# A change to a kernel

A Trainium2 kernel in raw Bass. Each change is traced through the code before it is run; then its result is given, and at the end why.

## The inputs

The reference program's inputs, by name, type and shape:

~~~text
x: float32 [1250, 768]
src: int32 [20000]
dst: int32 [20000]
edge_type_8: int32 [20000]
edge_weight: float32 [20000]
L0_gnn_W1: float32 [768, 2048]
L0_gnn_att_src1: float32 [4, 512]
L0_gnn_att_dst1: float32 [4, 512]
L0_gnn_b1: float32 [2048]
L0_gnn_W2: float32 [2048, 768]
L0_gnn_att_src2: float32 [1, 768]
L0_gnn_att_dst2: float32 [1, 768]
L0_gnn_b2: float32 [768]
L1_gnn_W1: float32 [8, 768, 768]
L1_gnn_root1: float32 [768, 768]
L1_gnn_b1: float32 [768]
L1_gnn_W2: float32 [8, 768, 768]
L1_gnn_root2: float32 [768, 768]
L1_gnn_b2: float32 [768]
L2_gnn_Wd: float32 [768, 24]
L2_gnn_bd: float32 [24]
L2_gnn_Wu: float32 [24, 768]
L2_gnn_bu: float32 [768]
L2_gnn_W1: float32 [768, 256]
L2_gnn_b1: float32 [256]
L2_gnn_W2: float32 [256, 768]
L2_gnn_b2: float32 [768]
L3_gnn_W: float32 [64, 64]
L3_gnn_attn_l: float32 [1, 12, 64]
L3_gnn_attn_r: float32 [1, 12, 64]
L3_gnn_W_res: float32 [64, 64]
~~~

## The kernel

This version passes the check below. Parts that the changes do not touch are left out, as marked.

~~~python
from contextlib import ExitStack
import concourse.bass as bass
from concourse import mybir
F32 = mybir.dt.float32
BF16 = mybir.dt.bfloat16
F16 = mybir.dt.float16
I32 = mybir.dt.int32
ALU = mybir.AluOpType
ACT = mybir.ActivationFunctionType
AX_X = mybir.AxisListType.X
P = 125
NEVER = 30000.0
class Chain:
    def __init__(self, eng, done):
        self.eng, self.done, self.base, self.k = eng, done, 0, 0
    def mark(self, ins):
        ins.then_inc(self.done, 1)
        self.k += 1
    def wait(self):
        self.eng.wait_ge(self.done, self.base + self.k)
    def __call__(self, ins):
        self.mark(ins)
        self.wait()
    def loop(self, i, per):
        self.before = self.base + self.k
        self.base, self.k = self.before + i * per, 0
    def end(self, trips, per):
        assert self.k == per, f"{self.k} signals an iteration, not {per}"
        self.base, self.k = self.before + trips * per, 0
def build(nc, a, out):
    N, D = a["x"].shape
    E, = a["src"].shape
    NT = N // P
    KD = D // 128
    HD = D // 2
    GT = 5
    ET = -(-E // 128)
    EP = ET + GT
    NG = -(-ET // GT)
    R = a["L1_gnn_W1"].shape[0]
    FULL = E // 128
    TAIL = E - FULL * 128
    ROWS1 = ET - 128
    assert TAIL and GT * NG <= EP
    CW = [417, 417, 416]
    CO = [0, 417, 834]
# ... lines 47 to 49 left out
    BOT = a["L2_gnn_Wd"].shape[1]
    G2 = a["L2_gnn_W1"].shape[1]
    KG2 = G2 // 128
    PRE = 4
    SLOPE = 0.2
    ABSENT = -1e30
    FLOOR = -1e29
    TINY = 1e-16
    EPS = 1e-5
    PARTS = [(0, 4), (4, 4), (8, NT - 8)]
    with ExitStack() as ctx:
        def sb(name, shape, dt=F32):
            return ctx.enter_context(nc.sbuf_tensor(name, shape, dt))
        def sem(name):
            return ctx.enter_context(nc.semaphore(name))
        def dram(name, shape, dt=F32):
            return nc.dram_tensor(name, shape, dt).ap()
        bank = [ctx.enter_context(nc.psum_tensor(f"bank{i}", [128, 512], F32)) for i in range(8)]
# ... lines 68 to 75 left out
        DST, SRC, TYP, EW, REL_W, TMP = range(6)
# ... lines 77 to 84 left out
        stats = sb("stats", [P, NT, 2, 6])
        moments = sb("moments", [P, NT, 2])
        rstd = sb("rstd", [P, NT])
        node = N // P * D
        fixed = 2 * node + KD * N
        REST = 26300
        arena = sb("arena", [128, fixed + REST])
        def cut(at, *shape, dt=F32, parts=128):
            n = 1
            for k in shape:
                n *= k
            if dt in (BF16, F16):
                n //= 2
            v = arena[0:parts, at:at + n]
            if dt != F32:
                v = v.bitcast(dt)
            names = "abcd"[:len(shape)]
            if len(shape) > 1:
                v = v.rearrange(f"p ({' '.join(names)}) -> p {' '.join(names)}", **dict(zip(names, shape)))
            return v
        node_a = cut(0, NT, D, parts=P)
        node_b = cut(node, NT, D, parts=P)
        xT = cut(2 * node, KD, N)
        rest = fixed
        lncount = cut(rest, NT, N, parts=P)
        at = rest + NT * N
# ... lines 111 to 125 left out
        at = rest + NT * N
# ... lines 127 to 154 left out
        mx = sb("mx", [P, 4])
        neg_mx = sb("neg_mx", [P, 4])
        den = sb("den", [P, 4])
        rden = sb("rden", [P, 4])
        al_s = sb("al_s", [P, NT])
        al_d = sb("al_d", [P, NT])
        w_rel = cut(rest, 2, KD, D)
        at = rest + 2 * KD * D
        gathered = cut(at, GT, D)
        pick = cut(at + GT * D, GT, P + 3)[:, :, 0:P]
        y_stage = cut(at + GT * (D + 128), 4, D, parts=P)
        bias_row = cut(at + GT * (D + 128) + 4 * D, D, parts=P)
        assert at + GT * (D + 128) + 5 * D <= rest + REST
        wd = cut(rest, KD, BOT)
        wu = cut(rest + 256, D, parts=BOT)
        bd_col = cut(rest + 256 + D, 1, parts=BOT)
        bu_row = cut(rest + 260 + D, D, parts=P)
        tT = cut(rest + 260 + 2 * D, N, parts=BOT)
        gw1 = cut(rest + 260 + 2 * D + N, KD, G2)
        gb1_row = cut(rest + 260 + 2 * D + N + KD * G2, G2, parts=P)
        gcn_at = rest + 260 + 2 * D + N + KD * G2 + G2
        assert gcn_at <= rest + 2 * KD * D
        gw2 = cut(rest, KG2, D)
        zT = cut(rest + KG2 * D, KG2, N)
        gb2_row = cut(rest + KG2 * D + KG2 * N, D, parts=P)
        at += GT * (D + 128) + 5 * D
        xs = cut(at, NT, G2, parts=P)
        assert at + NT * G2 <= rest + REST, at + NT * G2 - rest
        agg2 = cut(2 * node, NT, G2, parts=P)
        count_d = dram("count_d", [N, N])
        inv_d = dram("inv_d", [N * R, 1])
        y_d = dram("y_d", [R * N, D])
# ... lines 187 to 199 left out
        piece_made, piece_taken = sem("piece_made"), sem("piece_taken")
        score_masked, weight_made = sem("score_masked"), sem("weight_made")
        score_turned, turned_taken = sem("score_turned"), sem("turned_taken")
        agg_made, agg_taken = sem("agg_made"), sem("agg_taken")
        elu_in, elu_exp, hidden_ready = sem("elu_in"), sem("elu_exp"), sem("hidden_ready")
        hidden_turned, hT_ready, part_made, part_taken = sem("hidden_turned"), sem("hT_ready"), sem("part_made"), sem("part_taken")
        h_made, h_ready = sem("h_made"), sem("h_ready")
        diag_made, s_spread, s_row_ready = sem("diag_made"), sem("s_spread"), sem("s_row_ready")
# ... lines 208 to 211 left out
        t_made, t_taken = sem("t_made"), sem("t_taken")
        w_in_loaded, w_out_loaded = sem("w_in_loaded"), sem("w_out_loaded")
        att_loaded, b1_loaded = sem("att_loaded"), sem("b1_loaded")
        x_loaded = [sem(f"x_loaded{i}") for i in range(2)]
        x_used = sem("x_used")
        bulk_loaded = sem("bulk_loaded")
        slab_loaded = [sem(f"slab_loaded{i}") for i in range(2)]
        slab_used = sem("slab_used")
        y_made, y_staged = sem("y_made"), sem("y_staged")
        y_stored = [sem(f"y_stored{i}") for i in range(4)]
        root_made, root_taken = sem("root_made"), sem("root_taken")
        pick_ready = [sem(f"pick_ready{i}") for i in range(GT)]
        row_landed = [sem(f"row_landed{i}") for i in range(GT)]
        slot_used = [sem(f"slot_used{i}") for i in range(GT)]
        sum_made, sum_taken = sem("sum_made"), sem("sum_taken")
        mm_made, mm_taken = sem("mm_made"), sem("mm_taken")
        sqrt_in, sqrt_done = sem("sqrt_in"), sem("sqrt_done")
# ... lines 229 to 231 left out
        def spread(v, n):
            return v.partition_broadcast(n)
        def settle(eng):
            eng.sem_inc(gate, 1)
        phases = {}
        def next_phase(eng):
            n = phases[eng] = phases.get(eng, 0) + 1
            eng.drain().then_inc(phase_end, 1)
            eng.wait_ge(phase_end, 5 * n)
        def unit(u):
            return u + 1 + PRE
        counts = {}
        def tick(name, by=1):
            counts[name] = counts.get(name, 0) + by
            return counts[name]
        PIECES = [(k, c) for k in range(KD) for c in range(3)]
        def pe_turn(pe, name, src, kd):
            for k in range(kd):
                for c, (t0, nt) in enumerate(PARTS):
                    q = tick(name) - 1
                    if q >= 6:
                        pe.wait_ge(piece_taken, q - 5)
                    for t in range(nt):
                        ins = pe.transpose(bank[q % 6][:, t * P:(t + 1) * P], src[:, t0 + t, k * 128:(k + 1) * 128], ident[0:P, 0:P])
                    ins.then_inc(piece_made, 1)
        def act_turn(act, name, dst, kd):
            for k in range(kd):
                for c, (t0, nt) in enumerate(PARTS):
                    q = tick(name) - 1
                    act.wait_ge(piece_made, q + 1)
                    act.copy(dst[:, k, t0 * P:(t0 + nt) * P], bank[q % 6][:, 0:nt * P]).then_inc(piece_taken, 1)
        def dve_norm(dve, chain, t, to):
            for d in range(NT):
                for h in range(2):
                    chain.mark(dve.bn_stats(stats[:, d, h], t[:, d, h * HD:(h + 1) * HD]))
            chain.wait()
            for d in range(NT):
                chain.mark(dve.bn_aggr(moments[:, d], stats[:, d].rearrange("p a b -> p (a b)")))
            chain.wait()
            dve.tensor_scalar(rstd[:], moments[:, :, 1], EPS, None, op0=ALU.add).then_inc(sqrt_in, 1)
            dve.wait_ge(sqrt_done, tick("sqrt_dve"))
            chain(dve.reciprocal(rstd[:], rstd[:]))
            for d in range(NT):
                dve.tensor_scalar(to[:, d], t[:, d], moments[:, d, 0:1], rstd[:, d:d + 1], op0=ALU.subtract, op1=ALU.mult).then_inc(ln_done, 1)
        def act_sqrt(act, name, v):
            act.wait_ge(sqrt_in, tick(name))
            act.activation(v, v, ACT.Sqrt).then_inc(sqrt_done, 1)
# ... lines 279 to 312 left out
        def dve_units(dve, chain, uh, sc, srow, leave, late, part):
            dve.wait_ge(s_row_ready, uh + 1)
            for s in range(-1, NT + 3):
                if s + 1 < NT:
                    dve_unit_mask(dve, chain, uh * NT + (s + 1), s + 1, sc, srow)
                if 0 <= s - 2 < NT:
                    leave(uh * NT + (s - 2), s - 2)
                if late and 0 <= s - 2 < NT:
                    late(uh * NT + (s - 2), s - 2)
                if part and 0 <= s - 3:
                    part(uh * NT + (s - 3), s - 3)
        def act_ln(act, which, tmp):
            for d in range(NT):
                act.wait_ge(ln_in, which * NT + d + 1)
                act.activation(tmp[:, d % 2], tmp[:, d % 2], ACT.Ln).then_inc(ln_out, 1)
        def dve_ln(dve, chain, which, tmp):
            for d in range(NT + 1):
                if d < NT:
                    chain(dve.tensor_scalar(tmp[:, d % 2], lncount[:, d], 1.0, None, op0=ALU.max))
                    dve.tensor_scalar(lncount[:, d], lncount[:, d], 0.5, ABSENT, op0=ALU.is_lt, op1=ALU.mult).then_inc(ln_in, 1)
                if d:
                    dve.wait_ge(ln_out, which * NT + d)
                    chain(dve.tensor_tensor(lncount[:, d - 1], lncount[:, d - 1], tmp[:, (d - 1) % 2], op=ALU.add))
        def act_unit_exp(act, u, d, sc):
            act.wait_ge(score_masked, unit(u))
            act.activation(sc[:, d % 2], sc[:, d % 2], ACT.Exp, bias=neg_mx[:, d % 4:d % 4 + 1],
                           accum_out=den[:, d % 4:d % 4 + 1]).then_inc(weight_made, 1)
        def dve_unit_mask(dve, chain, u, d, sc, srow):
            dve.wait_ge(score_turned, unit(u - 2))
            chain(dve.scalar_tensor_tensor(sc[:, d % 2], srow, al_d[:, d:d + 1], s_row_low, op0=ALU.add, op1=ALU.max))
            settle(dve)
            chain(dve.tensor_tensor_reduce(out=sc[:, d % 2], in0=sc[:, d % 2], in1=lncount[:, d], scale=1.0, scalar=FLOOR,
                                           op0=ALU.add, op1=ALU.max, accum_out=mx[:, d % 4:d % 4 + 1]))
            dve.tensor_scalar(neg_mx[:, d % 4:d % 4 + 1], mx[:, d % 4:d % 4 + 1], -1.0, None, op0=ALU.mult).then_inc(score_masked, 1)
        def pe_unit_turn(pe, u, d, sc):
            pe.wait_ge(weight_made, unit(u))
            pe.wait_ge(turned_taken, unit(u - 1))
            for c, (t0, nt) in enumerate(PARTS):
                for t in range(nt):
                    ins = pe.transpose(bank[c][0:P, t * P:(t + 1) * P], sc[:, d % 2, (t0 + t) * P:(t0 + t + 1) * P], ident[0:P, 0:P])
            ins.then_inc(score_turned, 1)
        def act_unit_take(act, u, d, tsc):
            act.wait_ge(score_turned, unit(u))
            act.wait_ge(agg_made, unit(u - 2))
            for c, (t0, nt) in enumerate(PARTS):
                ins = act.copy(tsc[:, d % 2, t0:t0 + nt], bank[c][0:P, 0:nt * P].rearrange("p (t n) -> p t n", n=P))
            ins.then_inc(turned_taken, 1)
        def pe_unit_sum(pe, u, d, tsc, banks, feats):
            pe.wait_ge(turned_taken, unit(u))
            pe.wait_ge(agg_taken, unit(u - 2))
            for t in range(NT):
                for b, f in zip(banks, feats(t)):
                    w = f.shape[-1]
                    ins = pe.matmul(bank[b][0:P, 0:w], tsc[:, d % 2, t], f, start=(t == 0), stop=(t == NT - 1))
            ins.then_inc(agg_made, 1)
        def dve_unit_rden(dve, chain, u, d, add):
            dve.wait_ge(agg_made, unit(u))
            q = slice(d % 4, d % 4 + 1)
            chain(dve.tensor_scalar(rden[:, q], den[:, q], TINY, None, op0=ALU.add if add else ALU.max))
            chain(dve.reciprocal(rden[:, q], rden[:, q]))
            return rden[:, q]
        def dve_s_row(dve, uh, sd):
            for t in range(NT):
                dve.wait_ge(s_spread, unit(uh * NT + (t - 2)))
                dve.tensor_scalar(sd[:, t % 2], ident[0:P, 0:P], al_s[:, t:t + 1], None, op0=ALU.mult).then_inc(diag_made, 1)
        def pe_s_row(pe, uh, sd):
            pe.wait_ge(turned_taken, unit(uh * NT - 1))
            for t in range(NT):
                pe.wait_ge(diag_made, uh * NT + (t + 1))
                pe.matmul(bank[t // 4][0:P, (t % 4) * P:(t % 4 + 1) * P], ones[0:P, 0:P], sd[:, t % 2], start=True, stop=True).then_inc(s_spread, 1)
        def act_s_row(act, uh, srow):
            act.wait_ge(s_spread, unit(uh * NT + (NT - 1)))
            for c, (t0, nt) in enumerate(PARTS):
                v = slice(t0 * P, (t0 + nt) * P)
                act.copy(srow[:, v], bank[c][0:P, 0:nt * P])
                ins = act.activation(s_row_low[:, v], bank[c][0:P, 0:nt * P], ACT.Copy, scale=SLOPE)
            ins.then_inc(s_row_ready, 1)
        def run_of(eng, d):
            first = eng.value_load(table[0:1, d:d + 1], min_val=0, max_val=NT * NG)
            end = eng.value_load(table[0:1, d + 1:d + 2], min_val=0, max_val=NT * NG)
            return first, end
        def done_before(eng, p):
            return eng.value_load(table[0:1, NT:NT + 1], min_val=1, max_val=NT * NG) * p if p else 0
        def sum_pool(pool, p, src_d, width):
            past = done_before(pool, p)
            for d in range(NT):
                first, end = run_of(pool, d)
                with pool.Fori(first, end) as j:
                    for k in range(GT):
                        pool.wait_ge(pick_ready[k], j + past + 1)
                        settle(pool)
                        pool.indirect_dma_start(gathered[:, k, 0:width], None, src_d,
                                                bass.IndirectOffsetOnAxis(ap=idx_slot[:, k:k + 1], axis=0)).then_inc(row_landed[k], 16)
# ... lines 406 to 422 left out
        def sum_pe(pe, p, width):
            halves = [(h * HD, HD) for h in range(2)] if width == D else [(0, width)]
            past = done_before(pe, p)
            pe.wait_ge(iota_ready, 1)
            for d in range(NT):
                first, end = run_of(pe, d)
                acc = bank[2 * (d % 2):2 * (d % 2) + 2]
                q = tick("sum_pe")
                if q > 2:
                    pe.wait_ge(sum_taken, q - 2)
                for (o, w), b in zip(halves, acc):
                    pe.matmul(b[0:P, 0:w], zeros[0:1, 0:P], iota_row[0:1, 0:w], start=True, stop=False)
                with pe.Fori(first, end) as j:
                    for k in range(GT):
                        pe.wait_ge(pick_ready[k], j + past + 1)
                        pe.wait_ge(row_landed[k], (j + past + 1) * 16)
                        for (o, w), b in zip(halves, acc):
                            ins = pe.matmul(b[0:P, 0:w], pick[:, k], gathered[:, k, o:o + w], start=False, stop=False)
                        ins.then_inc(slot_used[k], 1)
                for (o, w), b in zip(halves, acc):
                    ins = pe.matmul(b[0:P, 0:w], zeros[0:1, 0:P], iota_row[0:1, 0:w], start=False, stop=True)
                ins.then_inc(sum_made, 1)
        block = ctx.enter_context(nc.Block())
        @block.sync
        def _(sp):
# ... lines 448 to 462 left out
            with sp.Fori(0, H0) as h:
                sp.wait_ge(h_made, unit(h * NT - 1))
                sp.dma_start(w_in, a["L0_gnn_W1"].rearrange("(k p) c -> p k c", p=128)[:, :, bass.ds(h * C0, C0)]).then_inc(w_in_loaded, 16)
                sp.wait_ge(agg_taken, unit(h * NT - 1))
                sp.dma_start(att_rows[:, 0], spread(a["L0_gnn_att_src1"][bass.ds(h, 1), :].rearrange("o c -> (o c)"), P)).then_inc(att_loaded, 16)
                sp.dma_start(att_rows[:, 1], spread(a["L0_gnn_att_dst1"][bass.ds(h, 1), :].rearrange("o c -> (o c)"), P)).then_inc(att_loaded, 16)
                sp.dma_start(b1_row, spread(a["L0_gnn_b1"][bass.ds(h * C0, C0)], P)).then_inc(b1_loaded, 16)
                sp.wait_ge(part_made, unit(h * NT - 1))
                sp.dma_start(w_out, a["L0_gnn_W2"][bass.ds(h * C0, C0), :].rearrange("(k p) c -> p k c", p=128)).then_inc(w_out_loaded, 16)
            next_phase(sp)
            sp.dma_start(wide_rows[:, 0], spread(a["L0_gnn_att_src2"][0, :], P)).then_inc(att_loaded, 16)
            sp.dma_start(wide_rows[:, 1], spread(a["L0_gnn_att_dst2"][0, :], P)).then_inc(att_loaded, 16)
            sp.dma_start(b2_row, spread(a["L0_gnn_b2"], P)).then_inc(b1_loaded, 16)
            for d in range(NT):
                if d >= 2:
                    sp.wait_ge(x_used, d - 1)
                sp.dma_start(x_slot[:, d % 2], a["x"][d * P:(d + 1) * P, :]).then_inc(x_loaded[d % 2], 16)
            next_phase(sp)
            for c in range(2):
                with sp.Fori(0, R // 2) as q:
                    for s in range(2):
                        for n in range(NT):
                            i = (s * NT + n) % 4
                            sp.wait_ge(y_staged, unit((c * R + q * 2 + s) * NT + n))
                            sp.dma_start(y_d[bass.ds((q * 2 + s) * N + n * P, P), :], y_stage[:, i]).then_inc(y_stored[i], 16)
                next_phase(sp)
            for v, t in ((wd, a["L2_gnn_Wd"].rearrange("(k p) c -> p k c", p=128)), (wu, a["L2_gnn_Wu"]),
                         (bd_col, a["L2_gnn_bd"].rearrange("(p o) -> p o", o=1)), (bu_row, spread(a["L2_gnn_bu"], P)),
                         (gw1, a["L2_gnn_W1"].rearrange("(k p) c -> p k c", p=128)), (gb1_row, spread(a["L2_gnn_b1"], P))):
                sp.dma_start(v, t).then_inc(bulk_loaded, 16)
            for c in range(2):
# ... lines 494 to 513 left out
        def _(pool):
            pool.memset(ident[:], 0.0).then_inc(consts, 1)
            pool.memset(ones[:], 1.0).then_inc(consts, 1)
            pool.memset(zeros[:], 0.0).then_inc(consts, 1)
            pool.memset(tri, 0.0).then_inc(consts, 1)
            pool.wait_ge(consts, 4)
            pool.affine_select(out=ident[:], in_=ident[:], compare_op=ALU.not_equal, fill=1.0, base=0,
                               pattern=[[-1, 128]], channel_multiplier=1).then_inc(consts, 1)
            pool.affine_select(out=tri, in_=tri, compare_op=ALU.is_ge, fill=1.0, base=0,
                               pattern=[[-1, NT + 1]], channel_multiplier=1).then_inc(consts, 1)
            pool.iota(iota_row[:], pattern=[[1, N]], base=0, channel_multiplier=0, allow_small_or_imprecise_dtypes=True).then_inc(consts, 1)
            pool.iota(start_i, pattern=[[1, 1]], base=0, channel_multiplier=P).then_inc(consts, 1)
            next_phase(pool)
            pool.memset(node_a, 0.0).then_inc(acc_cleared, 1)
            pool.wait_ge(inv_stored, 16)
            with pool.Fori(0, NG) as g:
                pool.tensor_copy(idx_slot[:], idx_cnt[:, bass.ds(g * GT, GT)]).then_inc(pool_step, 1)
                pool.wait_ge(pool_step, g * 2 + 1)
                settle(pool)
                for k in range(GT):
                    pool.indirect_dma_start(w_slot[:, k:k + 1], None, inv_d,
                                            bass.IndirectOffsetOnAxis(ap=idx_slot[:, k:k + 1], axis=0)).then_inc(w_landed, 16)
                pool.wait_ge(w_landed, (g + 1) * 16 * GT)
                pool.tensor_copy(edge[:, REL_W, bass.ds(g * GT, GT)], w_slot[:]).then_inc(pool_step, 1)
                pool.wait_ge(pool_step, g * 2 + 2)
            next_phase(pool)
            next_phase(pool)
            pool.iota(iota_row[:], pattern=[[1, N]], base=0, channel_multiplier=0, allow_small_or_imprecise_dtypes=True).then_inc(iota_ready, 1)
            for c in range(2):
                W, root, b = (a[f"L1_gnn_{n}{c + 1}"] for n in ("W", "root", "b"))
                pool.dma_start(w_rel[:, 0], root.rearrange("(k p) c -> p k c", p=128)).then_inc(slab_loaded[0], 16)
                pool.dma_start(bias_row, spread(b, P)).then_inc(bias_loaded, 16)
                with pool.Fori(0, R // 2) as q:
                    for s in range(2):
                        pool.wait_ge(slab_used, q * 2 + (c * (R + 1) + s + 1))
                        pool.dma_start(w_rel[:, 1 - s], W[bass.ds(q * 2 + s, 1), :, :].rearrange("o (k p) c -> p (o k) c", p=128)).then_inc(slab_loaded[1 - s], 16)
                for i in range(4):
                    pool.wait_ge(y_stored[i], 16 * (R * NT // 4 * (c + 1) + 1))
                sum_pool(pool, c, y_d, D)
                next_phase(pool)
            for c in range(2):
                pool.wait_ge(xs_stored, 16 * (c + 1))
                sum_pool(pool, 2 + c, xs_d, G2)
            next_phase(pool)
            next_phase(pool)
            pool.memset(w3, 0.0).then_inc(w3_cleared, 1)
            next_phase(pool)
        @block.scalar
        def _(act):
            for s in (y_staged, turned_taken, weight_made, hT_ready):
                act.sem_inc(s, PRE)
            act_turn(act, "turn_act", xT, KD)
            act_ln(act, 0, score)
            act_sqrt(act, "sqrt_act", dinv[:])
            next_phase(act)
            with act.Fori(0, H0) as h:
                for n in range(NT):
                    act.wait_ge(h_made, unit(h * NT + n))
                    if n == 0:
                        act.wait_ge(agg_made, unit(h * NT - 1))
                    act.copy(h_head[:, n], bank[5 + n % 2][0:P, 0:C0]).then_inc(h_ready, 1)
                act_s_row(act, h, s_row)
                act_units(act, h, score, turned_score, True)
            next_phase(act)
            act_s_row(act, H0, s_row)
            act_units(act, H0, score, turned_score, False)
            act_sqrt(act, "sqrt_act", rstd[:])
            next_phase(act)
            for c in range(2):
                act_turn(act, "turn_act", xT, KD)
                with act.Fori(0, R // 2) as q:
                    for s in range(2):
                        for n in range(NT):
                            i = (s * NT + n) % 4
                            act.wait_ge(y_made, unit((c * R + q * 2 + s) * NT + n))
                            act.wait_ge(y_stored[i], (q * 5 + (c * 5 * R // 2 + (s * NT + n) // 4 + 1)) * 16)
                            act.copy(y_stage[:, i, 0:HD], bank[2 * i][0:P, 0:HD])
                            act.copy(y_stage[:, i, HD:D], bank[2 * i + 1][0:P, 0:HD]).then_inc(y_staged, 1)
                if c == 1:
                    act_sqrt(act, "sqrt_act", rstd[:])
                next_phase(act)
            act_turn(act, "turn_act", xT, KD)
            act.wait_ge(bulk_loaded, 16 * 7)
            for c, (t0, nt) in enumerate(PARTS):
                act.wait_ge(t_made, c + 1)
                act.activation(tT[:, t0 * P:(t0 + nt) * P], bank[6][0:BOT, 0:nt * P], ACT.Relu, bias=bd_col).then_inc(t_taken, 1)
            act_turn(act, "turn_act", xT, KD)
            next_phase(act)
            act_turn(act, "turn_act", zT, KG2)
            act_sqrt(act, "sqrt_act", rstd[:])
            next_phase(act)
            act_ln(act, 1, ln_tmp3)
            act_turn(act, "turn_act", xT, KD)
            act.wait_ge(w3_turned, 1)
            act.copy(w3T.rearrange("p a b -> p (a b)"), bank[6][:, 0:256]).then_inc(w3T_ready, 1)
            for n in range(NT):
                for g in range(3):
                    q = 3 * n + g
                    act.wait_ge(f_made, q + 1)
                    act.copy(res3[:, n, g * 256:(g + 1) * 256].rearrange("p (c f) -> p c f", c=2),
                             bank[q % 6][0:P, :].rearrange("p (c i f) -> p c i f", c=2, i=2)[:, :, 1]).then_inc(r_taken, 1)
            next_phase(act)
            with act.Fori(0, H3) as h:
                act_s_row(act, h + (H0 + 1), s_row3)
                act_units(act, h + (H0 + 1), score3, turned3, False)
            act_sqrt(act, "sqrt_act", rstd[:])
        @block.tensor
        def _(pe):
            for s in (s_spread, score_turned, agg_made, h_made, part_made, y_made, hidden_turned):
                pe.sem_inc(s, PRE)
            pe.sem_inc(slab_used, 1)
            for s in hot_used + slot_used:
                pe.sem_inc(s, 1)
            pe.wait_ge(consts, 8)
            pe.wait_ge(diag_ready, 1)
            for i in range(4):
                w = 128 if i % 2 == 0 else ROWS1
# ... lines 631 to 642 left out
            pe_turn(pe, "turn_pe", node_a, KD)
            pe.wait_ge(piece_taken, counts["turn_pe"])
            pe.wait_ge(table_ready, 1)
            for d in range(NT):
# ... lines 647 to 664 left out
            with pe.Fori(0, H0) as h:
                pe.wait_ge(w_in_loaded, (h + 1) * 16)
                for n in range(NT):
                    if n < 2:
                        pe.wait_ge(hT_ready, unit(h * NT - 1))
                        pe.wait_ge(part_taken, unit(h * NT - 1))
                    else:
                        pe.wait_ge(h_ready, h * NT + (n - 1))
                    for k in range(KD):
                        ins = pe.matmul(bank[5 + n % 2][0:P, 0:C0], xT[:, k, n * P:(n + 1) * P], w_in[:, k], start=(k == 0), stop=(k == KD - 1))
                    ins.then_inc(h_made, 1)
                pe_s_row(pe, h, s_diag)
                pe.wait_ge(w_out_loaded, (h + 1) * 16)
# ... lines 678 to 680 left out
            pe_units(pe, H0, score, turned_score, lambda d: [3 + 2 * (d % 2), 4 + 2 * (d % 2)],
                     lambda t: [node_a[:, t, 0:HD], node_a[:, t, HD:D]], False)
            next_phase(pe)
            for c in range(2):
                pe_turn(pe, "turn_pe", node_a if c else node_b, KD)
                pe.wait_ge(piece_taken, counts["turn_pe"])
                pe.wait_ge(slab_loaded[0], 16 * (c * (1 + R // 2) + 1))
                def product(n, i, slab):
                    for h in range(2):
                        for k in range(KD):
                            ins = pe.matmul(bank[2 * i + h][0:P, 0:HD], xT[:, k, n * P:(n + 1) * P],
                                            w_rel[:, slab, k, h * HD:(h + 1) * HD], start=(k == 0), stop=(k == KD - 1))
                    return ins
                for n in range(NT):
                    if n >= 4:
                        pe.wait_ge(root_taken, c * NT + n - 3)
                    product(n, n % 4, 0).then_inc(root_made, 1)
                pe.drain().then_inc(slab_used, 1)
                pe.wait_ge(root_taken, (c + 1) * NT)
                with pe.Fori(0, R // 2) as q:
                    for s in range(2):
                        pe.wait_ge(slab_loaded[1 - s], (q + (c * (1 + R // 2) + 2 if s else c * (R // 2) + 1)) * 16)
                        for n in range(NT):
                            u = (c * R + q * 2 + s) * NT + n
                            pe.wait_ge(y_staged, unit(u - 4))
                            product(n, (s * NT + n) % 4, 1 - s).then_inc(y_made, 1)
                        pe.drain().then_inc(slab_used, 1)
                pe.wait_ge(y_staged, unit((c + 1) * R * NT - 1))
                sum_pe(pe, c, D)
                next_phase(pe)
            pe_turn(pe, "turn_pe", node_b, KD)
            pe.wait_ge(piece_taken, counts["turn_pe"])
            pe.wait_ge(bulk_loaded, 16 * 7)
            for c, (t0, nt) in enumerate(PARTS):
# ... lines 715 to 727 left out
            pe_turn(pe, "turn_pe", node_a, KD)
            pe.wait_ge(piece_taken, counts["turn_pe"])
            for n in range(NT):
                if n >= 2:
# ... lines 732 to 755 left out
            pe.wait_ge(w3T_ready, 1)
            pe.wait_ge(piece_taken, counts["turn_pe"])
            for n in range(NT):
                for g in range(3):
# ... lines 760 to 768 left out
            with pe.Fori(0, H3) as h:
                pe_s_row(pe, h + (H0 + 1), s_diag3)
                pe_units(pe, h + (H0 + 1), score3, turned3, lambda d: [3 + d % 2], lambda t: [node_a[:, t, bass.ds(h * C3, C3)]], False)
        @block.vector
        def _(dve):
            chain = Chain(dve, dve_step)
            for s in (score_masked, agg_taken, hidden_ready, part_taken):
                dve.sem_inc(s, PRE)
            chain.mark(dve.memset(raw[:, 0], int(NEVER)))
            chain.mark(dve.memset(raw[:, 1:3], 0))
            chain.mark(dve.memset(rows[:, 3], 0.0))
            chain.mark(dve.memset(edge[:, DST, ET:EP], NEVER))
            chain.mark(dve.memset(edge[:, SRC:EW + 1, ET:EP], 0.0))
# ... lines 782 to 865 left out
            A_STEPS = 8 * NT + 1
# ... lines 867 to 877 left out
                def leave_a(u, d):
                    r = dve_unit_rden(dve, chain, u, d, True)
                    dve.wait_ge(hidden_turned, unit(u - 2))
                    b = bank[3 + d % 2][0:P, 0:C0]
                    chain(dve.scalar_tensor_tensor(hidden[:, d % 2], b, r, b1_row, op0=ALU.mult, op1=ALU.add))
                    dve.tensor_scalar(b, hidden[:, d % 2], 0.0, None, op0=ALU.min).then_inc(elu_in, 1)
                def elu_a(u, d):
                    dve.wait_ge(elu_exp, u + 1)
                    chain(dve.scalar_tensor_tensor(hidden[:, d % 2], bank[3 + d % 2][0:P, 0:C0], -1.0, hidden[:, d % 2], op0=ALU.add, op1=ALU.max))
                    settle(dve)
                    dve.drain().then_inc(hidden_ready, 1)
                    dve.drain().then_inc(agg_taken, 1)
                def part_a(u, d):
                    dve.wait_ge(part_made, unit(u))
                    for g in range(2):
                        v = node_a[:, d, g * HD:(g + 1) * HD]
                        ins = dve.tensor_tensor(v, v, bank[6 + g][0:P, 0:HD], op=ALU.add)
                    ins.then_inc(part_taken, 1)
# ... lines 896 to 906 left out
            def leave_b(u, d):
                r = dve_unit_rden(dve, chain, u, d, True)
                for g in range(2):
                    v = slice(g * HD, (g + 1) * HD)
                    chain.mark(dve.scalar_tensor_tensor(node_b[:, d, v], bank[3 + 2 * (d % 2) + g][0:P, 0:HD], r, b2_row[:, v], op0=ALU.mult, op1=ALU.add))
                chain.wait()
                settle(dve)
                dve.drain().then_inc(agg_taken, 1)
                dve.wait_ge(x_loaded[d % 2], 16 * (d // 2 + 1))
                dve.tensor_tensor(node_b[:, d], node_b[:, d], x_slot[:, d % 2], op=ALU.add).then_inc(x_used, 1)
            dve_units(dve, chain, H0, score, s_row, leave_b, None, None)
            dve.wait_ge(x_used, NT)
            dve_norm(dve, chain, node_b, node_b)
            next_phase(dve)
            for c in range(2):
                dve.wait_ge(bias_loaded, 16 * (1 + c))
                for n in range(NT):
                    dve.wait_ge(root_made, c * NT + n + 1)
                    for g in range(2):
                        v = slice(g * HD, (g + 1) * HD)
                        ins = dve.tensor_tensor(node_a[:, n, v], bank[2 * (n % 4) + g][0:P, 0:HD], bias_row[:, v], op=ALU.add)
                    ins.then_inc(root_taken, 1)
                def take(d):
                    for g in range(2):
                        v = node_a[:, d, g * HD:(g + 1) * HD]
                        chain.mark(dve.tensor_tensor(v, v, bank[2 * (d % 2) + g][0:P, 0:HD], op=ALU.add))
                    chain.wait()
                    if c == 0:
                        return dve.tensor_scalar(node_a[:, d], node_a[:, d], 0.0, None, op0=ALU.max)
                    return dve.tensor_tensor(node_b[:, d], node_b[:, d], node_a[:, d], op=ALU.add)
# ... lines 937 to 942 left out
            for n in range(NT):
# ... lines 944 to 947 left out
                chain.wait()
                dve.tensor_tensor(node_a[:, n], node_a[:, n], node_b[:, n], op=ALU.add).then_inc(mm_taken, 1)
            for n in range(NT):
                dve.wait_ge(mm_made, NT + n + 1)
                dve.tensor_scalar(xs[:, n], bank[6 + n % 2][0:P, 0:G2], dinv[:, n:n + 1], None, op0=ALU.mult).then_inc(mm_taken, 1)
            dve.drain().then_inc(xs_ready, 1)
            def take_1(d):
                chain(dve.tensor_tensor(agg2[:, d], bank[2 * (d % 2)][0:P, 0:G2], xs[:, d], op=ALU.add))
                chain(dve.scalar_tensor_tensor(agg2[:, d], agg2[:, d], dinv[:, d:d + 1], gb1_row, op0=ALU.mult, op1=ALU.add))
                return dve.tensor_scalar(xs[:, d], agg2[:, d], 0.0, dinv[:, d:d + 1], op0=ALU.max, op1=ALU.mult)
            def take_2(d):
                chain(dve.tensor_tensor(agg2[:, d], bank[2 * (d % 2)][0:P, 0:G2], xs[:, d], op=ALU.add))
                return dve.tensor_scalar(agg2[:, d], agg2[:, d], dinv[:, d:d + 1], None, op0=ALU.mult)
# ... lines 961 to 989 left out
            with dve.Fori(0, H3) as h:
                C_STEPS = 4 * NT + 2
# ... lines 992 to 996 left out
                def leave_c(u, d):
                    r = dve_unit_rden(dve, chain, u, d, False)
                    v = res3[:, d, bass.ds(h * C3, C3)]
                    dve.scalar_tensor_tensor(v, bank[3 + d % 2][0:P, 0:C3], r, v, op0=ALU.mult, op1=ALU.add).then_inc(agg_taken, 1)
# ... lines 1001 to 1007 left out
_INS = ['x', 'src', 'dst', 'edge_type_8', 'edge_weight', 'L0_gnn_W1', 'L0_gnn_att_src1', 'L0_gnn_att_dst1', 'L0_gnn_b1',
# ... lines 1009 to 1011 left out
def kernel(**inputs):
# ... lines 1013 to 1018 left out
    for name in _INS:
        v = _np.ascontiguousarray(inputs[name])
        arrays[f"in_{name}_dram"] = v
        args[name] = nc.dram_tensor(f"in_{name}_dram", v.shape, _mybir.dt.from_np(v.dtype), kind="ExternalInput").ap()
    out = nc.dram_tensor("out_0_dram", inputs["x"].shape, _mybir.dt.float32, kind="ExternalOutput").ap()
# ... lines 1024 to 1027 left out
~~~

## The check

Each version is built for the chip and then run in the instruction-level simulator with its race detector on. The run must end, and the outputs must be finite and agree with the reference within bounds. A version can fail by a data race, a semaphore race, a deadlock, NaN or inf, wrong values, a read of memory that it has not written, or a refusal by the build. The simulator fills memory that was never written with NaN and refuses most reads of bytes that still belong to an earlier tile. The race detector takes semaphore waits and drains, with what follows from them, as order. Queue order serves between TensorE's matmuls and transposes, except in the row-tile case below; on another engine it does not order a compute instruction's write after an earlier compute instruction's read, whatever the distance. It also counts as data races, when nothing orders them, two engines on one PSUM bank and 32-partition quadrant, reads included; two matmuls from different row tiles of one tiling mode into one bank and quadrant; and two Pool instructions in which different Q7 cores both read or both write the same 16 partitions, the cores being counted from each operand's start partition. A wait on an engine's compute instruction covers its earlier compute instructions. Most reads of SBUF or PSUM bytes last written under another tensor's name are refused, padding included.

## Change 1, to the kernel above

~~~diff
--- before.py
+++ after.py
@@ -2,6 +2,7 @@
 import concourse.bass as bass
 from concourse import mybir
 F32 = mybir.dt.float32
+F32R = mybir.dt.float32r
 BF16 = mybir.dt.bfloat16
 F16 = mybir.dt.float16
 I32 = mybir.dt.int32
@@ -88,6 +89,21 @@
         node = N // P * D
         fixed = 2 * node + KD * N
         REST = 26300
+        def placed(name, at, *shape, dt=F32R):
+            n = 1
+            for k in shape:
+                n *= k
+            with nc.sbuf_tensor(name + "_before", [128, at], F32), nc.sbuf_tensor(name, [128, n], dt) as t:
+                v = t[:, :]
+            names = "abcd"[:len(shape)]
+            return v.rearrange(f"p ({' '.join(names)}) -> p {' '.join(names)}", **dict(zip(names, shape)))
+        xT_hi = placed("xT_hi", 2 * node, KD, N)
+        xT_lo = placed("xT_lo", 2 * node + KD * N, KD, N)
+        w_at = 2 * (node + KD * N)
+        HW = KD * HD
+        w_raw = placed("w_raw", w_at, 2, KD, HD, dt=F32)
+        w_hi = placed("w_hi", w_at + 2 * HW, 2, KD, HD)
+        w_lo = placed("w_lo", w_at + 4 * HW, 2, KD, HD)
         arena = sb("arena", [128, fixed + REST])
         def cut(at, *shape, dt=F32, parts=128):
             n = 1
@@ -158,13 +174,11 @@
         rden = sb("rden", [P, 4])
         al_s = sb("al_s", [P, NT])
         al_d = sb("al_d", [P, NT])
-        w_rel = cut(rest, 2, KD, D)
-        at = rest + 2 * KD * D
-        gathered = cut(at, GT, D)
-        pick = cut(at + GT * D, GT, P + 3)[:, :, 0:P]
-        y_stage = cut(at + GT * (D + 128), 4, D, parts=P)
-        bias_row = cut(at + GT * (D + 128) + 4 * D, D, parts=P)
-        assert at + GT * (D + 128) + 5 * D <= rest + REST
+        gathered = cut(w_at, GT, D)
+        pick = cut(w_at + GT * D, GT, P + 3)[:, :, 0:P]
+        y_stage = cut(w_at + 6 * HW, 4, HD, parts=P)
+        bias_row = cut(w_at + 6 * HW + 4 * HD, D, parts=P)
+        assert w_at + 6 * HW + 4 * HD + D <= rest + REST
         wd = cut(rest, KD, BOT)
         wu = cut(rest + 256, D, parts=BOT)
         bd_col = cut(rest + 256 + D, 1, parts=BOT)
@@ -173,11 +187,11 @@
         gw1 = cut(rest + 260 + 2 * D + N, KD, G2)
         gb1_row = cut(rest + 260 + 2 * D + N + KD * G2, G2, parts=P)
         gcn_at = rest + 260 + 2 * D + N + KD * G2 + G2
-        assert gcn_at <= rest + 2 * KD * D
+        assert gcn_at <= w_at and GT * (D + 128) <= 6 * HW
         gw2 = cut(rest, KG2, D)
         zT = cut(rest + KG2 * D, KG2, N)
         gb2_row = cut(rest + KG2 * D + KG2 * N, D, parts=P)
-        at += GT * (D + 128) + 5 * D
+        at = w_at + 6 * HW
         xs = cut(at, NT, G2, parts=P)
         assert at + NT * G2 <= rest + REST, at + NT * G2 - rest
         agg2 = cut(2 * node, NT, G2, parts=P)
@@ -215,11 +229,10 @@
         x_loaded = [sem(f"x_loaded{i}") for i in range(2)]
         x_used = sem("x_used")
         bulk_loaded = sem("bulk_loaded")
-        slab_loaded = [sem(f"slab_loaded{i}") for i in range(2)]
-        slab_used = sem("slab_used")
-        y_made, y_staged = sem("y_made"), sem("y_staged")
+        raw_loaded = [sem(f"raw_loaded{i}") for i in range(2)]
+        w_ready, prod_made, prod_taken = sem("w_ready"), sem("prod_made"), sem("prod_taken")
+        piece_high = sem("piece_high")
         y_stored = [sem(f"y_stored{i}") for i in range(4)]
-        root_made, root_taken = sem("root_made"), sem("root_taken")
         pick_ready = [sem(f"pick_ready{i}") for i in range(GT)]
         row_landed = [sem(f"row_landed{i}") for i in range(GT)]
         slot_used = [sem(f"slot_used{i}") for i in range(GT)]
@@ -254,12 +267,19 @@
                     for t in range(nt):
                         ins = pe.transpose(bank[q % 6][:, t * P:(t + 1) * P], src[:, t0 + t, k * 128:(k + 1) * 128], ident[0:P, 0:P])
                     ins.then_inc(piece_made, 1)
-        def act_turn(act, name, dst, kd):
+        def act_turn(act, name, dst, kd, done=None):
             for k in range(kd):
                 for c, (t0, nt) in enumerate(PARTS):
                     q = tick(name) - 1
                     act.wait_ge(piece_made, q + 1)
-                    act.copy(dst[:, k, t0 * P:(t0 + nt) * P], bank[q % 6][:, 0:nt * P]).then_inc(piece_taken, 1)
+                    act.copy(dst[:, k, t0 * P:(t0 + nt) * P], bank[q % 6][:, 0:nt * P]).then_inc(done or piece_taken, 1)
+        def dve_turn_low(dve, c):
+            for q in range(3 * KD):
+                k, (t0, nt) = q // 3, PARTS[q % 3]
+                v = slice(t0 * P, (t0 + nt) * P)
+                dve.wait_ge(piece_high, 3 * KD * c + q + 1)
+                b = (3 * KD * (c + 1) + q) % 6
+                dve.tensor_tensor(xT_lo[:, k, v], bank[b][:, 0:nt * P], xT_hi[:, k, v].bitcast(F32), op=ALU.subtract).then_inc(piece_taken, 1)
         def dve_norm(dve, chain, t, to):
             for d in range(NT):
                 for h in range(2):
@@ -479,12 +499,12 @@
                 sp.dma_start(x_slot[:, d % 2], a["x"][d * P:(d + 1) * P, :]).then_inc(x_loaded[d % 2], 16)
             next_phase(sp)
             for c in range(2):
-                with sp.Fori(0, R // 2) as q:
-                    for s in range(2):
+                with sp.Fori(0, R) as r:
+                    for h in range(2):
                         for n in range(NT):
-                            i = (s * NT + n) % 4
-                            sp.wait_ge(y_staged, unit((c * R + q * 2 + s) * NT + n))
-                            sp.dma_start(y_d[bass.ds((q * 2 + s) * N + n * P, P), :], y_stage[:, i]).then_inc(y_stored[i], 16)
+                            i = (h * NT + n) % 4
+                            sp.wait_ge(prod_taken, unit(r * (2 * NT) + ((c * (R + 1) + 1) * 2 + h) * NT + n))
+                            sp.dma_start(y_d[bass.ds(r * N + n * P, P), h * HD:(h + 1) * HD], y_stage[:, i]).then_inc(y_stored[i], 16)
                 next_phase(sp)
             for v, t in ((wd, a["L2_gnn_Wd"].rearrange("(k p) c -> p k c", p=128)), (wu, a["L2_gnn_Wu"]),
                          (bd_col, a["L2_gnn_bd"].rearrange("(p o) -> p o", o=1)), (bu_row, spread(a["L2_gnn_bu"], P)),
@@ -541,14 +561,17 @@
             pool.iota(iota_row[:], pattern=[[1, N]], base=0, channel_multiplier=0, allow_small_or_imprecise_dtypes=True).then_inc(iota_ready, 1)
             for c in range(2):
                 W, root, b = (a[f"L1_gnn_{n}{c + 1}"] for n in ("W", "root", "b"))
-                pool.dma_start(w_rel[:, 0], root.rearrange("(k p) c -> p k c", p=128)).then_inc(slab_loaded[0], 16)
                 pool.dma_start(bias_row, spread(b, P)).then_inc(bias_loaded, 16)
-                with pool.Fori(0, R // 2) as q:
-                    for s in range(2):
-                        pool.wait_ge(slab_used, q * 2 + (c * (R + 1) + s + 1))
-                        pool.dma_start(w_rel[:, 1 - s], W[bass.ds(q * 2 + s, 1), :, :].rearrange("o (k p) c -> p (o k) c", p=128)).then_inc(slab_loaded[1 - s], 16)
+                for h in range(2):
+                    if c:
+                        pool.wait_ge(w_ready, unit(2 * (R + 1) * c + h - 2))
+                    pool.dma_start(w_raw[:, h], root.rearrange("(k p) c -> p k c", p=128)[:, :, h * HD:(h + 1) * HD]).then_inc(raw_loaded[h], 16)
+                with pool.Fori(0, R) as r:
+                    for h in range(2):
+                        pool.wait_ge(w_ready, unit(r * 2 + ((c * (R + 1) + 1) * 2 + h - 2)))
+                        pool.dma_start(w_raw[:, h], W[bass.ds(r, 1), :, h * HD:(h + 1) * HD].rearrange("o (k p) c -> p (o k) c", p=128)).then_inc(raw_loaded[h], 16)
                 for i in range(4):
-                    pool.wait_ge(y_stored[i], 16 * (R * NT // 4 * (c + 1) + 1))
+                    pool.wait_ge(y_stored[i], 16 * (R * 2 * NT // 4 * (c + 1) + 1))
                 sum_pool(pool, c, y_d, D)
                 next_phase(pool)
             for c in range(2):
@@ -560,7 +583,7 @@
             next_phase(pool)
         @block.scalar
         def _(act):
-            for s in (y_staged, turned_taken, weight_made, hT_ready):
+            for s in (prod_taken, turned_taken, weight_made, hT_ready):
                 act.sem_inc(s, PRE)
             act_turn(act, "turn_act", xT, KD)
             act_ln(act, 0, score)
@@ -580,15 +603,18 @@
             act_sqrt(act, "sqrt_act", rstd[:])
             next_phase(act)
             for c in range(2):
-                act_turn(act, "turn_act", xT, KD)
-                with act.Fori(0, R // 2) as q:
-                    for s in range(2):
+                act_turn(act, "turn_act", xT_hi, KD, piece_high)
+                for h in range(2):
+                    for n in range(NT):
+                        act.wait_ge(prod_made, unit((c * (R + 1) * 2 + h) * NT + n))
+                        act.copy(node_a[:, n, h * HD:(h + 1) * HD], bank[(h * NT + n) % 4][0:P, 0:HD]).then_inc(prod_taken, 1)
+                with act.Fori(0, R) as r:
+                    for h in range(2):
                         for n in range(NT):
-                            i = (s * NT + n) % 4
-                            act.wait_ge(y_made, unit((c * R + q * 2 + s) * NT + n))
-                            act.wait_ge(y_stored[i], (q * 5 + (c * 5 * R // 2 + (s * NT + n) // 4 + 1)) * 16)
-                            act.copy(y_stage[:, i, 0:HD], bank[2 * i][0:P, 0:HD])
-                            act.copy(y_stage[:, i, HD:D], bank[2 * i + 1][0:P, 0:HD]).then_inc(y_staged, 1)
+                            i = (h * NT + n) % 4
+                            act.wait_ge(prod_made, unit(r * (2 * NT) + ((c * (R + 1) + 1) * 2 + h) * NT + n))
+                            act.wait_ge(y_stored[i], (r * 5 + (c * 5 * R + (h * NT + n) // 4 + 1)) * 16)
+                            act.copy(y_stage[:, i], bank[i][0:P, 0:HD]).then_inc(prod_taken, 1)
                 if c == 1:
                     act_sqrt(act, "sqrt_act", rstd[:])
                 next_phase(act)
@@ -619,9 +645,8 @@
             act_sqrt(act, "sqrt_act", rstd[:])
         @block.tensor
         def _(pe):
-            for s in (s_spread, score_turned, agg_made, h_made, part_made, y_made, hidden_turned):
+            for s in (s_spread, score_turned, agg_made, h_made, part_made, prod_made, hidden_turned):
                 pe.sem_inc(s, PRE)
-            pe.sem_inc(slab_used, 1)
             for s in hot_used + slot_used:
                 pe.sem_inc(s, 1)
             pe.wait_ge(consts, 8)
@@ -684,28 +709,23 @@
             for c in range(2):
                 pe_turn(pe, "turn_pe", node_a if c else node_b, KD)
                 pe.wait_ge(piece_taken, counts["turn_pe"])
-                pe.wait_ge(slab_loaded[0], 16 * (c * (1 + R // 2) + 1))
-                def product(n, i, slab):
+                def half_product(m, p, h):
+                    pe.wait_ge(w_ready, unit(m))
+                    for n in range(NT):
+                        pe.wait_ge(prod_taken, unit(p + (n - 4)))
+                        b, v = bank[(h * NT + n) % 4][0:P, 0:HD], slice(n * P, (n + 1) * P)
+                        for k in range(KD):
+                            pe.matmul(b, xT_hi[:, k, v], w_hi[:, h, k], start=(k == 0), stop=False)
+                            pe.matmul(b, xT_hi[:, k, v], w_lo[:, h, k], start=False, stop=False)
+                            ins = pe.matmul(b, xT_lo[:, k, v], w_hi[:, h, k], start=False, stop=(k == KD - 1))
+                        ins.then_inc(prod_made, 1)
+                m0 = c * (R + 1) * 2
+                for h in range(2):
+                    half_product(m0 + h, (m0 + h) * NT, h)
+                with pe.Fori(0, R) as r:
                     for h in range(2):
-                        for k in range(KD):
-                            ins = pe.matmul(bank[2 * i + h][0:P, 0:HD], xT[:, k, n * P:(n + 1) * P],
-                                            w_rel[:, slab, k, h * HD:(h + 1) * HD], start=(k == 0), stop=(k == KD - 1))
-                    return ins
-                for n in range(NT):
-                    if n >= 4:
-                        pe.wait_ge(root_taken, c * NT + n - 3)
-                    product(n, n % 4, 0).then_inc(root_made, 1)
-                pe.drain().then_inc(slab_used, 1)
-                pe.wait_ge(root_taken, (c + 1) * NT)
-                with pe.Fori(0, R // 2) as q:
-                    for s in range(2):
-                        pe.wait_ge(slab_loaded[1 - s], (q + (c * (1 + R // 2) + 2 if s else c * (R // 2) + 1)) * 16)
-                        for n in range(NT):
-                            u = (c * R + q * 2 + s) * NT + n
-                            pe.wait_ge(y_staged, unit(u - 4))
-                            product(n, (s * NT + n) % 4, 1 - s).then_inc(y_made, 1)
-                        pe.drain().then_inc(slab_used, 1)
-                pe.wait_ge(y_staged, unit((c + 1) * R * NT - 1))
+                        half_product(r * 2 + (m0 + 2 + h), r * (2 * NT) + (m0 + 2 + h) * NT, h)
+                pe.wait_ge(prod_taken, unit((m0 + 2 * (R + 1)) * NT - 1))
                 sum_pe(pe, c, D)
                 next_phase(pe)
             pe_turn(pe, "turn_pe", node_b, KD)
@@ -772,7 +792,7 @@
         @block.vector
         def _(dve):
             chain = Chain(dve, dve_step)
-            for s in (score_masked, agg_taken, hidden_ready, part_taken):
+            for s in (w_ready, score_masked, agg_taken, hidden_ready, part_taken):
                 dve.sem_inc(s, PRE)
             chain.mark(dve.memset(raw[:, 0], int(NEVER)))
             chain.mark(dve.memset(raw[:, 1:3], 0))
@@ -919,14 +939,28 @@
             dve_norm(dve, chain, node_b, node_b)
             next_phase(dve)
             for c in range(2):
+                dve_turn_low(dve, c)
+                def split(m, i, h):
+                    dve.wait_ge(raw_loaded[h], (i + 1) * 16)
+                    dve.wait_ge(prod_made, unit(m * NT + (-NT - 1)))
+                    chain(dve.tensor_copy(w_hi[:, h], w_raw[:, h]))
+                    dve.tensor_tensor(w_lo[:, h], w_raw[:, h], w_hi[:, h].bitcast(F32), op=ALU.subtract).then_inc(w_ready, 1)
+                m0 = c * (R + 1) * 2
+                for h in range(2):
+                    if m0 + h >= 2:
+                        split(m0 + h, c * (R + 1), h)
+                    else:
+                        dve.wait_ge(raw_loaded[h], 16)
+                        chain(dve.tensor_copy(w_hi[:, h], w_raw[:, h]))
+                        dve.tensor_tensor(w_lo[:, h], w_raw[:, h], w_hi[:, h].bitcast(F32), op=ALU.subtract).then_inc(w_ready, 1)
+                with dve.Fori(0, R) as r:
+                    chain.loop(r, 2)
+                    for h in range(2):
+                        split(r * 2 + (m0 + 2 + h), r + (c * (R + 1) + 1), h)
+                    chain.end(R, 2)
                 dve.wait_ge(bias_loaded, 16 * (1 + c))
-                for n in range(NT):
-                    dve.wait_ge(root_made, c * NT + n + 1)
-                    for g in range(2):
-                        v = slice(g * HD, (g + 1) * HD)
-                        ins = dve.tensor_tensor(node_a[:, n, v], bank[2 * (n % 4) + g][0:P, 0:HD], bias_row[:, v], op=ALU.add)
-                    ins.then_inc(root_taken, 1)
                 def take(d):
+                    chain(dve.tensor_tensor(node_a[:, d], node_a[:, d], bias_row, op=ALU.add))
                     for g in range(2):
                         v = node_a[:, d, g * HD:(g + 1) * HD]
                         chain.mark(dve.tensor_tensor(v, v, bank[2 * (d % 2) + g][0:P, 0:HD], op=ALU.add))
~~~

### Trace

1. Hunks in order.
- `F32R` is added.
- `placed` makes xT_hi, xT_lo, w_raw, w_hi and w_lo, tensors laid over bytes that `arena` takes next.
- gathered, pick, y_stage, bias_row and xs move, and w_rel goes.
- slab_loaded, slab_used, y_made, y_staged, root_made and root_taken go. raw_loaded, w_ready, prod_made, prod_taken and piece_high arrive.
- `act_turn` gains `done`, and `dve_turn_low` is new.
- SP stores half rows. Pool loads half slabs into w_raw.
- ACT copies root products into node_a and relation products into y_stage.
- PE runs three f32r matmuls per k on banks 0 to 3.
- DVE splits weights, and `take` adds the bias.

2. Sizes. `CW` sums to 1250 and the old factor of 5 per two passes gives NT = 10, so N = 1250. `res3` spans three groups of 256, so D = 768, KD = 6, HD = 384, HW = 2304. node = 7680, fixed = rest = 22860, w_at = 30360.
- In floats: xT_hi 15360–22860, xT_lo 22860–30360, w_raw 30360–34968, w_hi to 39576, w_lo to 44184, y_stage to 45720, bias_row to 46488.
- The arena ends at 49160, so the third assert holds. `GT * (D + 128)` is 4480 against 13824.
- gcn_at is rest + 3046 + 7·G2. For G2 = 256 that is rest + 4838, below w_at, and xs ends at 46744. G2 up to 384 also fits.

3. Does `placed` land where the arithmetic says? The filler precedes the tensor and both are released before arena is opened, so the base is shared if allocation is a stack. The xT_lo filler is 22860·4 = 91440 bytes, 16 past a multiple of 32. If sizes were rounded to 32, xT_lo would end four floats inside w_raw. The Trainium skill does not say how the builder rounds. Element alignment, which the skill's SBUF page requires, holds for 4 bytes. This stays a risk, not a finding.

4. Turning. In c = 0, PE pieces carry q = 18 to 35 on banks q % 6, and ACT raises piece_high after each copy. DVE waits for `3 * KD * c + q + 1`, which is 1, 2, …, 18. Its bank `(18 + q) % 6` equals ACT's. It reads after ACT, then raises piece_taken, which PE awaits before reusing the bank. For c = 1 the numbers are 19 to 36 and bank offset 36, again 0. piece_taken changes incrementing engine only across `next_phase`. The final PE wait covers xT_lo, and through piece_high xT_hi. DVE has one PSUM input and one SBUF input, which the PSUM page permits.

5. Weights. w_ready starts at PRE = 4.
- The root split for h makes it h + 5. Pool at r = 0 waits for unit(h) = h + 5, so w_raw[h] has been read before reload. At r = 1 it waits for unit(h + 2), the r = 0 split.
- raw_loaded[h] is 16 for root and 32 for r = 0, matching `(i + 1) * 16` with i = 1. The last of c = 0 is (R + 1)·16; c = 1 root uses i = R + 1, giving (R + 2)·16. Each semaphore has one transfer in flight.
- A split of m waits for prod_made unit((m − 1)·NT − 1), the last product of m − 2, the previous user of that half. m = 2 waits for unit(9) = 14, which is PRE plus ten products.
- `chain` separates the w_hi write from its read. Two chain signals per trip match `chain.loop(r, 2)` and `chain.end(R, 2)`.

6. Products. PE waits for unit(m) = m + 5 on w_ready, and for product index u waits unit(u − 4). For u = 0 that is 1, already met. For u = 4 it is 5, the copy from bank 0. Two halves are 20 products, divisible by 4, so `(h * NT + n) % 4` is u % 4 throughout. `start` is true only on the first of 18 matmuls. The operands are F32R tensors written by ACT copies and DVE results; 384 output columns fit a bank.

7. Is accuracy kept? hi·hi + hi·lo + lo·hi drops only lo·lo. If hi rounds, lo holds the remainder; the product of two remainders is small.

8. Staging. ACT's u at c = 0, r = 0, h = 0, n = 0 is 20, since root takes 0 to 19. Root copies fill both halves of node_a. SP uses the same index. Each slot is used five times per r: the waits are (r·5 + (h·10 + n)//4 + 1)·16, consistent with the initial 16 in the old wait. The last slot store of c = 0 gives 16·(5R + 1), exactly Pool's wait `16 * (R * 2 * NT // 4 * (c + 1) + 1)`. DRAM rows and halves are all written before gathering.

9. node_a. For c = 1 PE transposes read it first; ACT overwrites only after prod_made, which follows them in PE order. `take` reads the sum banks, so sum_made must precede that bank read; PE raises it after waiting for the last prod_taken, hence after ACT. The bias instruction itself stands inside take; the wait before take is in sum_dve, partly left out. The chain signal in take is outside any printed loop.

10. The new overlays. gathered covers 30360–34200, inside w_raw. Pool writes it after y_stored, which follows prod_taken, prod_made, w_ready and so the last w_raw reads. pick covers 34200–34840, inside w_raw[:, 1] (32664–34968). DVE writes pick, and DVE's last read there is the h = 1 `tensor_tensor` for w_lo, which raises w_ready but is not awaited by DVE. Queue order does not order a DVE write after its read. slot_used begins at 1, so its first wait adds nothing. Whether a chained step precedes the pick write lies in sum_dve, partly left out, so this is open.

11. The other overlays close by phase: xs over y_stage and bias_row is written after `next_phase` drains. gb2_row ends at rest + 4804 for G2 = 256, below w_at. Removed slab_used drains are replaced by prod_made, raised by the last matmul of each product.

12. Weighing. Every printed count closes, and no certain fault appears. The riskiest new access is pick over w_raw[:, 1], a data race if sum_dve has no own-engine wait first; the placement of xT_lo is next. PE's reads of w_hi close with `pe.wait_ge(w_ready, unit(m))`. The forecast is a pass, with real doubt toward a data race.

Verdict before the run: it passes the check (chance of passing: 56 in 100).

### Result

The version failed with a data race.

~~~text
RaceCondition: Single-core race (core 0)
WRITE(xT_lo) without proper synchronization with prior op WRITE(w_raw) that updates raw_loaded0 to 16, but this WRITE only waited on raw_loaded0 >= 0. The prior op is SDMA packets on SWDGE queue 0 (qPoolDynamic) engines 0,1,2,3,4,5,6,7,8,9,10,11,12,13,14,15 (#161 on engine 0).
Prior Instruction I-636 :  PL DMACopy out=[dt.float32@w_raw_set:[[4608, 128], [384, 6], [1, 384]]] in=[dt.float32@in_L1_gnn_root1_dram_set:[[768, 128], [98304, 6], [1, 384]]] queue=qPoolDynamic mode=Copy oob_is_err=True cce_op=AluOpType.bypass single_packet=False ant_dge_precooked=False  update:S[raw_loaded0]+=16
Current Instruction I-13510 : DVE TensorTensor wait:S[piece_high]>=18 out=[dt.float32r@xT_lo_set+7250:[[7500, 128], [1, 250]]] in=[dt.float32@bank5_set:[[512, 128], [1, 250]], dt.float32@xT_hi_set+7250:[[7500, 128], [1, 250]]] op=AluOpType.subtract  update:S[piece_taken]++1
~~~

## Trying a fix

Step 3 found it as a risk. The filler of `xT_lo` is 91440 bytes, rounded to 91456, so `xT_lo` runs from float 22864 to 30364. Its write at +7250, 250 wide, enters `w_raw` at 30360, which Pool's root load (I-636) fills. `w_at` must clear it.

~~~diff
--- before.py
+++ after.py
@@ -100,5 +100,5 @@
         xT_hi = placed("xT_hi", 2 * node, KD, N)
         xT_lo = placed("xT_lo", 2 * node + KD * N, KD, N)
-        w_at = 2 * (node + KD * N)
+        w_at = 2 * (node + KD * N) + 8
         HW = KD * HD
         w_raw = placed("w_raw", w_at, 2, KD, HD, dt=F32)
~~~

`w_at` becomes 30368, 121472 bytes, a multiple of 32, so `w_raw` and the cuts over it agree, and even the padded end of `xT_lo`, 30368, stays below. `bias_row` ends at 46496 and `xs`, for G2 = 256, at 46752, below 49160. The hidden risk is step 10: `pick` is written over DVE's last `w_raw` read, safe only if the left-out part of `sum_dve` waits on its own engine first. Chance of passing: 70 in 100.

The patched version failed with a data race.

~~~text
RaceCondition: Single-core race (core 0)
WRITE(arena) without proper synchronization with prior op READ(w_raw) which is DVE instruction #1736, but this WRITE is only synchronized with DVE instructions through #1735.
Prior Instruction I-13555 : DVE TensorTensor wait:S[dve_step]>=R[DVE_tmp_13552] out=[dt.float32r@w_lo_set+2304:[[4608, 128], [1, 2304]]] in=[dt.float32@w_raw_set+2304:[[4608, 128], [1, 2304]], dt.float32@w_hi_set+2304:[[4608, 128], [1, 2304]]] op=AluOpType.subtract  update:S[w_ready]++1
[cut]
~~~

### A second try, on top of the first

The first fault is gone: the run passes the `xT_lo` write and shows the one that it hid, which step 10 left open. I-13555 is the subtract of `split` for h = 1: it reads `w_raw` from 2304 on and raises `w_ready`. Counted from the moved `w_at`, `pick` covers floats 3840 to 4480 of the 4608 in `w_raw`. The message is cut before the `arena` write, likely the first `pick` write in `sum_dve`. That write is covered through DVE instruction #1735, one short of the read, #1736. Pool and PE await `w_ready`; DVE itself never does, and `slot_used` starts at 1. A repair can make DVE await its last split. After `chain.end(R, 2)`, `w_ready` ends at 4 + m0 + 2(R + 1), which is `unit(m0 + 2 * (R + 1) - 1)`. One wait there covers both halves and both passes.

~~~diff
--- before.py
+++ after.py
@@ -959,4 +959,5 @@
                         split(r * 2 + (m0 + 2 + h), r + (c * (R + 1) + 1), h)
                     chain.end(R, 2)
+                dve.wait_ge(w_ready, unit(m0 + 2 * (R + 1) - 1))
                 dve.wait_ge(bias_loaded, 16 * (1 + c))
                 def take(d):
~~~

The wait counts every `w_ready` increment up to the last split of the pass, so any later `pick` write follows the last `w_raw` read. It cannot deadlock: all those increments come from DVE instructions already issued, and the increments of the next pass are ordered after the wait. The chain count is untouched. What remains is a further hidden fault, in the left-out part of `sum_dve` or in the numerical bounds, and nothing printed points to one. Chance of passing: 84 in 100.

The patched version passed the check.

The pass bears out both edits together: no run tried the wait without the moved `w_at`. The patched version was not run on a chip. It cures both overlaps' faults and keeps the whole change; DVE only waits for its own last splits. Under 32-byte rounding the padded end of `xT_lo` does not stay below `w_at`, but meets it at 30368. The second try guessed the `pick` writer from left-out lines. The `+ 8` fits these sizes alone; `placed` still asserts no aligned offset.

## Why change 1 failed

The deciding rule comes from the check and the first message: accesses by different engines to shared bytes, at least one of them a write, must be ordered by waits or drains. The 32-byte step is inferred; rounding to 64 would also move `w_raw`, to 30368, and remove the overlap. Before the change `xT` and `w_rel` were cuts of one `arena`, whose offsets no allocator rounds.

The check gives the second rule too: outside TensorE, queue order does not order a compute instruction's write after an earlier compute instruction's read. Before the change `pick` lay behind `w_rel`, and DVE did not read the weights at all.

A chip would be harmed by the first layout (not run): residuals can replace root weights before the split, and later `w_raw` loads can overwrite residuals still read by PE. For the `pick` write no harm on a chip is shown; there the added wait meets the check's rule.

The trace in hindsight. Step 3 did the deciding sum, "xT_lo would end four floats inside w_raw", then filed it as "a risk, not a finding", and step 12 ranked it below the `pick` doubt. Step 2's offsets assumed that the filler ended exactly at `at`. The other offsets, 61440, 121440, 139872 and 158304 bytes, are all multiples of 32; only `xT_lo` would move, and `placed` leaves no slack behind it. Step 5 covered `raw_loaded` but never tested the first root load against `dve_turn_low`: in the first pass Pool has no wait between `next_phase` and the root loads, and DVE waits for `raw_loaded` only after `dve_turn_low`, so an overlap had nothing to order it. Step 12's "Every printed count closes" holds for the semaphores, but no count shows whether two tensors share bytes, so "no certain fault appears" did not follow from it.

Step 10's suspicion, a DVE write over `w_raw[:, 1]` after DVE's own last read there, was hidden by the first fault and was borne out once that was gone. The run of the first try reported such a race on `arena`, and the second try, which adds one wait on `w_ready`, passed. Step 12 was right to call it a data race if no own-engine wait stood first.

To carry over. When tensors are laid over one another through filler allocations, test every byte offset against the allocator's rounding, and align any that is not a multiple or leave slack after it; a shift of a few floats suffices to make two unordered writers share bytes. Where a new overlay lets an engine other than TensorE write bytes that it has itself read, look for a wait or a drain that covers that read as well.
